# A change to a kernel

A Trainium2 kernel in Tile. Each change is traced through the code before it is run; then its result is given, and at the end why.

## The kernel

This version passes the check below.

~~~python
from contextlib import ExitStack
import concourse.bass as bass
import concourse.tile as tile
from concourse.ap import dram_disjoint_views
from concourse import mybir
from concourse.masks import make_identity
from concourse._compat import with_exitstack
F32 = mybir.dt.float32
U32 = mybir.dt.uint32
BF16 = mybir.dt.bfloat16
AF = mybir.ActivationFunctionType
ALU = mybir.AluOpType
AX = mybir.AxisListType
PSUM = bass.MemoryType.PSUM
DRAM = bass.MemoryType.DRAM
P = 128
TOPK = 4
PER = P - 2
BIG = float(2**23)
@with_exitstack
def kernel_body(
    ctx: ExitStack,
    tc: tile.TileContext,
    x: bass.AP,
    adjT: bass.AP,
    l0_w1: bass.AP,
    l0_b1: bass.AP,
    l0_w2: bass.AP,
    l0_b2: bass.AP,
    l1_w: bass.AP,
    l1_a: bass.AP,
    l2_ws: bass.AP,
    l2_wn: bass.AP,
    l3_k: bass.AP,
    l3_b: bass.AP,
    out: bass.AP,
):
    nc = tc.nc
    N, D = x.shape
    assert D == P
    T = -(-N // P)
    TAIL = N - (T - 1) * P
    KBS = [(k0, min(512, N - k0)) for k0 in range(0, N, 512)]
    NKB = len(KBS)
    GROUPS = [(t, min(t + 4, T)) for t in range(0, T, 4)]
    L0_RES = 5
    TAIL_RES = 6
    def width(t):
        return TAIL if t == T - 1 else P
    def cols(t):
        return slice(t * P, t * P + width(t))
    consts = ctx.enter_context(tc.tile_pool(name="consts", bufs=1))
    keep = ctx.enter_context(tc.tile_pool(name="keep", bufs=1))
    small = ctx.enter_context(tc.tile_pool(name="small", bufs=2))
    lay = ctx.enter_context(tc.tile_pool(name="lay", bufs=1))
    big = ctx.enter_context(tc.tile_pool(name="big", bufs=4))
    dram = ctx.enter_context(tc.tile_pool(name="dram", bufs=1, space=DRAM))
    ps_s = ctx.enter_context(tc.tile_pool(name="ps_s", bufs=2, space=PSUM))
    ps_a = ctx.enter_context(tc.tile_pool(name="ps_a", bufs=1, space=PSUM))
    ident = consts.tile([P, P], F32, name="ident")
    make_identity(nc, ident)
    ones = consts.tile([P, P], F32, name="ones")
    nc.vector.memset(ones, 1.0)
    ln_eps = consts.tile([P, 1], F32, name="ln_eps")
    nc.vector.memset(ln_eps, 1e-5)
    d2_eps = consts.tile([P, 1], F32, name="d2_eps")
    nc.vector.memset(d2_eps, 1e-10)
    xs = keep.tile([P, T, D], F32, name="xs")
    nc.vector.memset(xs[:, T - 1, :], 0.0)
    nc.scalar.dma_start(xs[:, : T - 1, :], x[: (T - 1) * P, :].rearrange("(t p) f -> p t f", p=P))
    nc.scalar.dma_start(xs[:TAIL, T - 1, :], x[(T - 1) * P :, :])
    def load_w(name, w):
        t = consts.tile([P, P], F32, name=name)
        nc.scalar.dma_start(t, w)
        return t
    def load_b(name, b):
        t = consts.tile([P, P], F32, name=name)
        nc.scalar.dma_start(t, bass.AP(tensor=b.tensor, offset=b.offset, ap=[[0, P], [1, P]]))
        return t
    w1, w2 = load_w("w1", l0_w1), load_w("w2", l0_w2)
    wg = load_w("wg", l1_w)
    ws, wn = load_w("ws", l2_ws), load_w("wn", l2_wn)
    w3 = load_w("w3", l3_k)
    b1, b2, b3 = load_b("b1", l0_b1), load_b("b2", l0_b2), load_b("b3", l3_b)
    a_nat = consts.tile([P, 2], F32, name="a_nat")
    with nc.allow_non_contiguous_dma(reason="256 elements"):
        nc.scalar.dma_start(
            a_nat, bass.AP(tensor=l1_a.tensor, offset=l1_a.offset, ap=[[1, P], [P, 2]])
        )
    ident_b = consts.tile([P, P], BF16, name="ident_b")
    nc.vector.tensor_copy(ident_b, ident)
    ones_b = consts.tile([P, P], BF16, name="ones_b")
    nc.vector.memset(ones_b, 1.0)
    node_id = consts.tile([P, T], F32, name="node_id")
    nc.gpsimd.iota(node_id, [[P, T]], base=0, channel_multiplier=1, allow_small_or_imprecise_dtypes=True)
    starts = consts.tile([P, T - 1], F32, name="starts")
    nc.gpsimd.iota(starts, [[PER, T - 1]], base=PER, channel_multiplier=0, allow_small_or_imprecise_dtypes=True)
    zero = consts.tile([P, 2 * T], F32, name="zero")
    nc.vector.memset(zero, 0.0)
    tri = consts.tile([P, P], F32, name="tri")
    nc.gpsimd.affine_select(
        out=tri, in_=ones, pattern=[[-1, P]], compare_op=ALU.is_ge, fill=0.0, base=0, channel_multiplier=1
    )
    pick = ident[:, 0:2]
    one_b = ones_b[:, 0:1]
    order_d = dram.tile([P * T, 2], F32, name="order_d")
    nowhere = consts.tile([P, T, 2], F32, name="nowhere")
    nc.vector.memset(nowhere[:, :, 0:1], 1e6)
    nc.vector.memset(nowhere[:, :, 1:2], -1e5)
    nc.scalar.dma_start(order_d.rearrange("(p t) c -> p t c", t=T), nowhere)
    table = dram.tile([P * T, N + 1], F32, name="table")
    turn = [0]
    def evacuate(dst, src):
        turn[0] ^= 1
        if turn[0]:
            nc.vector.tensor_copy(dst, src)
        else:
            nc.scalar.copy(dst, src)
    def pin(ins):
        return tc.keep_in_program_order(ins)
    def acc(b):
        return ps_a.tile([P, 512], F32, name=f"acc{b}")
    def span(g):
        return slice(GROUPS[g][0] * P, min(GROUPS[g][1] * P, N))
    def layernorm_relu(dst, g):
        t0, t1 = GROUPS[g]
        n = t1 - t0
        st = small.tile([P, 4, 6], F32, name="ln_st")
        mv = small.tile([P, 4, 2], F32, name="ln_mv")
        rs = small.tile([P, 4], F32, name="ln_rs")
        for t in range(t0, t1):
            nc.vector.bn_stats(st[:, t - t0, :], xs[:, t, :])
            nc.vector.bn_aggr(mv[:, t - t0, :], st[:, t - t0, :])
        root = nc.scalar.activation(rs[:, :n], mv[:, :n, 1], AF.Sqrt, bias=ln_eps)
        nc.vector.reciprocal(rs[:, :n], rs[:, :n])
        for t in range(t0, t1):
            nc.vector.tensor_scalar(
                dst[:, t, :],
                xs[:, t, :],
                mv[:, t - t0, 0:1],
                rs[:, t - t0 : t - t0 + 1],
                op0=ALU.subtract,
                op1=ALU.mult,
            )
        nc.scalar.activation(dst[:, t0:t1, :], dst[:, t0:t1, :], AF.Relu)
        return root
    def scale_nodes(dst, src, v, t0, t1):
        nc.vector.tensor_tensor(
            dst[:, t0:t1, :],
            src[:, t0:t1, :],
            v[:, t0:t1, None].to_broadcast([P, t1 - t0, D]),
            ALU.mult,
        )
    def inv_sqrt(name, v):
        r = small.tile([P, T], F32, name=name + "_s")
        nc.scalar.activation(r, v, AF.Sqrt)
        d = keep.tile([P, T], F32, name=name)
        nc.vector.reciprocal(d, r)
        return d
    def transposed(dst, src, g):
        t0, t1 = GROUPS[g]
        p = ps_s.tile([P, 512], F32, name="ps")
        for t in range(t0, t1):
            o = (t - t0) * P
            nc.tensor.transpose(
                p[:, o : o + width(t)], src[: width(t), t, :], ident[: width(t), : width(t)]
            )
        evacuate(dst[:, span(g)], p[:, : span(g).stop - span(g).start])
    def node_product(srcT, w, g, use):
        t0, t1 = GROUPS[g]
        p = ps_s.tile([P, 4, P], F32, name="ps")
        for t in range(t0, t1):
            if w is None:
                nc.tensor.transpose(p[: width(t), t - t0, :], srcT[:, cols(t)], ident)
            else:
                nc.tensor.matmul(
                    p[: width(t), t - t0, :], srcT[:, cols(t)], w, start=True, stop=True
                )
        for t in range(t0, t1):
            use(t, p[: width(t), t - t0, :])
    resident = {}
    pools = {}
    def chunk(i):
        if i in resident:
            return resident[i]
        if i >= T - pools["n"]:
            c = resident[i] = pools["res"].tile([P, N], F32, name=f"res{i}")
        else:
            c = big.tile([P, N + 1], F32, name="chunk", tag="big")
        pin(nc.sync.dma_start(c[: width(i), :N], adjT[i * P : i * P + width(i), :]))
        return c
    def aggregate(y, done, more=None, closed=True):
        out = [acc(b) for b in range(NKB)]
        last = T - pools["n"]
        def product(i, b):
            k0, n = KBS[b]
            w = width(i)
            nc.tensor.matmul(
                out[b][:, :n],
                y[:w, i, :],
                chunk(i)[:w, k0 : k0 + n],
                start=(i == 0),
                stop=(i == T - 1 and closed),
            )
        for i in range(last):
            if more is not None:
                more(i)
            resident[i] = chunk(i)
            for b in range(NKB):
                product(i, b)
            del resident[i]
            if i % 2 and last + i // 2 < T:
                chunk(last + i // 2)
        if more is not None:
            for i in range(last, T):
                more(i)
        for b in range(NKB):
            for i in range(last, T):
                product(i, b)
            if b:
                done(b - 1, out)
        done(NKB - 1, out)
    NG = len(GROUPS)
    degs = keep.tile([P, T], F32, name="degs")
    nc.vector.memset(degs, 1.0)
    l0 = ExitStack()
    res = l0.enter_context(tc.tile_pool(name="l0_res", bufs=1))
    pools.update(res=res, n=L0_RES)
    part = lay.tile([P, N], F32, name="part", tag="U")
    for i in range(T):
        c = chunk(i)
        w = width(i)
        if i == 0:
            nc.vector.tensor_copy(part, c[:, :N])
        else:
            nc.vector.tensor_tensor(part[:w, :], part[:w, :], c[:w, :N], ALU.add)
    pd = ps_s.tile([P, 512], F32, name="ps")
    for t in range(T):
        nc.tensor.matmul(
            pd[: width(t), t : t + 1], part[:, cols(t)], ones[:, :1], start=True, stop=True
        )
    nc.vector.tensor_copy(degs[:, : T - 1], pd[:, : T - 1])
    nc.vector.tensor_copy(degs[:TAIL, T - 1 :], pd[:TAIL, T - 1 : T])
    dinv = inv_sqrt("dinv", degs)
    h0 = lay.tile([P, T, D], F32, name="h0", tag="H")
    for g in range(NG):
        layernorm_relu(h0, g)
    nc.gpsimd.tensor_tensor(xs, xs, b2[:, None, :].to_broadcast([P, T, D]), ALU.add)
    y1 = lay.tile([P, T, D], F32, name="y1", tag="Y")
    for t0, t1 in GROUPS:
        scale_nodes(y1, h0, dinv, t0, t1)
    uT = lay.tile([P, N], F32, name="u1T", tag="U")
    z = lay.tile([P, T, D], F32, name="z", tag="Z")
    zT = lay.tile([P, N], F32, name="zT", tag="T")
    sq = keep.tile([P, T, 1], F32, name="sq")
    parts = res.tile([P, T, 3], BF16, name="parts")
    rest = res.tile([P, T, 2], F32, name="rest")
    sq_rows = res.tile([3, N], BF16, name="sq_rows")
    nc.vector.memset(z[:, T - 1, :], 0.0)
    def make_z(t, p):
        w = width(t)
        nc.vector.scalar_tensor_tensor(
            z[:w, t, :], p, dinv[:w, t : t + 1], b1[:w, :], op0=ALU.mult, op1=ALU.add
        )
    def to_z(g, s1):
        t0, t1 = GROUPS[g]
        k0, n = KBS[g]
        evacuate(uT[:, k0 : k0 + n], s1[g][:, :n])
        node_product(uT, w1, g, make_z)
        zv = z[:, t0:t1, :]
        nc.vector.scalar_tensor_tensor(zv, zv, 0.1, zv, op0=ALU.mult, op1=ALU.max)
        for t in range(t0, t1):
            junk = small.tile([P, D], F32, name="junk")
            nc.scalar.activation(junk, z[:, t, :], AF.Square, accum_out=sq[:, t, :])
        transposed(zT, z, g)
        r0, r1, r2 = sq[:, t0:t1, :], rest[:, t0:t1, 0:1], rest[:, t0:t1, 1:2]
        b0, b1_, b2_ = (parts[:, t0:t1, c : c + 1] for c in range(3))
        nc.vector.tensor_scalar(b0, r0, -0.5, None, op0=ALU.mult)
        nc.vector.scalar_tensor_tensor(r1, r0, -0.5, b0, op0=ALU.mult, op1=ALU.subtract)
        nc.vector.tensor_copy(b1_, r1)
        nc.vector.tensor_tensor(r2, r1, b1_, ALU.subtract)
        nc.vector.tensor_copy(b2_, r2)
        p = ps_s.tile([P, 512], F32, name="ps")
        for t in range(t0, t1):
            o = (t - t0) * P
            w = width(t)
            nc.tensor.matmul(
                p[:3, o : o + w], parts[:w, t, :], ident_b[:w, :w], start=True, stop=True
            )
        evacuate(sq_rows[:, span(g)], p[:3, : span(g).stop - span(g).start])
    aggregate(y1, to_z)
    wgT = consts.tile([P, P], F32, name="wgT")
    wga = consts.tile([P, 2], F32, name="wga")
    rep = consts.tile([P, P], F32, name="rep")
    p = ps_s.tile([P, 512], F32, name="ps")
    pin(nc.tensor.transpose(p[:, :P], wg, ident))
    nc.vector.tensor_copy(wgT, p[:, :P])
    p = ps_s.tile([P, 512], F32, name="ps")
    nc.tensor.matmul(p[:, :2], wgT, a_nat, start=True, stop=True)
    nc.vector.tensor_copy(wga, p[:, :2])
    nc.vector.tensor_scalar(rep, ones, wga[:, 1:2], None, op0=ALU.mult)
    top_v = keep.tile([P, T, 8], F32, name="top_v")
    top_i = keep.tile([P, T, 8], U32, name="top_i")
    strips = []
    nc.vector.memset(top_v[:, T - 1, :], 0.0)
    for t in range(T):
        w = width(t)
        s = big.tile([P, N + 1], F32, name="strip", tag="big")[:, :N]
        zz = [acc(b) for b in range(NKB)]
        for b, (k0, n) in enumerate(KBS):
            mm = nc.tensor.matmul(
                zz[b][:w, :n], zT[:, cols(t)], zT[:, k0 : k0 + n], start=True, stop=False
            )
            if t == 1 and b == 0:
                pin(mm)
        for b, (k0, n) in enumerate(KBS):
            nc.tensor.matmul(
                zz[b][:w, :n], ones_b[:3, :w], sq_rows[:, k0 : k0 + n], start=False, stop=True
            )
            nc.scalar.copy(s[:w, k0 : k0 + n], zz[b][:w, :n])
        strips.append(s)
        nc.vector.max(top_v[:w, t, :], s[:w, :])
        if t < T - 2:
            nc.vector.max_index(top_i[:w, t, :], top_v[:w, t, :], s[:w, :])
    def find_last(t):
        w = width(t)
        pin(nc.vector.max_index(top_i[:w, t, :], top_v[:w, t, :], strips[t][:w, :]))
    sim = keep.tile([P, T, TOPK], F32, name="sim")
    pin(
        nc.vector.scalar_tensor_tensor(
            sim, top_v[:, :, :TOPK], -2.0, sq.to_broadcast([P, T, TOPK]), op0=ALU.mult, op1=ALU.add
        )
    )
    pin(nc.vector.tensor_scalar(sim, sim, 0.0, None, op0=ALU.max))
    nc.scalar.activation(sim, sim, AF.Sqrt, bias=d2_eps)
    nc.scalar.activation(sim, sim, AF.Exp, scale=-0.5)
    find_last(T - 2)
    deg2 = small.tile([P, T, 1], F32, name="deg2")
    pin(nc.vector.tensor_reduce(deg2, sim, AX.X, ALU.add))
    deg2s = small.tile([P, T], F32, name="deg2s")
    pin(nc.vector.tensor_tensor(deg2s, deg2[:, :, 0], degs, ALU.add))
    dinv2 = inv_sqrt("dinv2", deg2s)
    y2 = lay.tile([P, T, D], F32, name="y2", tag="Y")
    ydr = dram.tile([N, D], F32, name="ydr")
    for t0, t1 in ((0, T // 2), (T // 2, T)):
        for t in range(t0, t1):
            if t % 2:
                nc.scalar.mul(y2[:, t, :], h0[:, t, :], dinv2[:, t : t + 1])
            else:
                nc.vector.tensor_scalar(
                    y2[:, t, :], h0[:, t, :], dinv2[:, t : t + 1], None, op0=ALU.mult
                )
        e = min(t1, T - 1)
        nc.scalar.dma_start(
            ydr[t0 * P : e * P, :].rearrange("(t p) f -> p t f", p=P), y2[:, t0:e, :]
        )
    nc.scalar.dma_start(ydr[(T - 1) * P :, :], y2[:TAIL, T - 1, :])
    find_last(T - 1)
    near = lay.tile([P, T, D], F32, name="near", tag="Z")
    def add_near(t, late=False):
        w = width(t)
        for k in range(TOPK):
            g = res.tile([P, D], F32, name="gath", bufs=24)
            nc.gpsimd.indirect_dma_start(
                out=g[:w, :],
                out_offset=None,
                in_=ydr[:, :],
                in_offset=bass.IndirectOffsetOnAxis(ap=top_i[:w, t, k : k + 1], axis=0),
            )
            if k == 0:
                first_term = nc.vector.tensor_scalar(
                    near[:w, t, :], g[:w, :], sim[:w, t, :1], None, op0=ALU.mult
                )
                if late:
                    pin(first_term)
            else:
                nc.vector.scalar_tensor_tensor(
                    near[:w, t, :],
                    g[:w, :],
                    sim[:w, t, k : k + 1],
                    near[:w, t, :],
                    op0=ALU.mult,
                    op1=ALU.add,
                )
    def vec(name, n=T, dt=F32):
        return keep.tile([P, n], dt, name=name)
    u2T = lay.tile([P, N], F32, name="u2T", tag="U")
    h1 = lay.tile([P, T, D], F32, name="h1", tag="H")
    hT = lay.tile([P, N], F32, name="h1T", tag="T")
    row_all = lay.tile([P, N], F32, name="row_all", tag="Y")
    r_nat, c_nat = vec("r_nat"), vec("c_nat")
    nc.vector.memset(r_nat[:, T - 1 :], 0.0)
    nc.vector.memset(c_nat[:, T - 1 :], 0.0)
    r_max = vec("r_max", NG)
    def add_l0(t, p):
        w = width(t)
        nc.vector.scalar_tensor_tensor(
            xs[:w, t, :], p, dinv2[:w, t : t + 1], xs[:w, t, :], op0=ALU.mult, op1=ALU.add
        )
    def to_h1(g, s2):
        t0, t1 = GROUPS[g]
        k0, n = KBS[g]
        for t in range(t0, t1):
            w = width(t)
            o = (t - t0) * P
            mm = nc.tensor.matmul(
                s2[g][:, o : o + w],
                near[:w, t, :],
                ident[:w, :w],
                start=False,
                stop=(t == t1 - 1),
            )
            if t == t0:
                tc.keep_in_program_order(mm)
        evacuate(u2T[:, k0 : k0 + n], s2[g][:, :n])
        node_product(u2T, w2, g, add_l0)
        return layernorm_relu(h1, g)
    def terms(g):
        t0, t1 = GROUPS[g]
        k0, n = KBS[g]
        transposed(hT, h1, g)
        p = ps_s.tile([P, 512], F32, name="ps")
        nc.tensor.matmul(p[:, :n], rep, hT[:, k0 : k0 + n], start=True, stop=True)
        nc.scalar.copy(row_all[:, k0 : k0 + n], p[:, :n])
        p = ps_s.tile([P, 512], F32, name="ps")
        for t in range(t0, t1):
            w = width(t)
            o = t - t0
            nc.tensor.matmul(p[:w, o : o + 1], hT[:, cols(t)], wga[:, 0:1], start=True, stop=True)
        dg = small.tile([P, 512], F32, name="dg")
        for a, e, w in ((t0, min(t1, T - 1), P), (max(t0, T - 1), t1, TAIL)):
            if a >= e:
                continue
            nc.vector.tensor_copy(c_nat[:w, a:e], p[:w, a - t0 : e - t0])
            m = slice(a * P, a * P + (e - a) * w)
            dv = dg[:w, : (e - a) * w].rearrange("p (t k) -> p t k", k=w)
            nc.vector.tensor_tensor(
                dv,
                row_all[:w, m].rearrange("p (t k) -> p t k", k=w),
                ident[:w, None, :w].to_broadcast([w, e - a, w]),
                ALU.mult,
            )
            nc.vector.tensor_reduce(r_nat[:w, a:e], dv, AX.X, ALU.add)
        nc.vector.tensor_reduce(r_max[:, g : g + 1], row_all[:, k0 : k0 + n], AX.X, ALU.max)
    roots = []
    def done_l0(g, s2):
        if g >= NG - 2:
            terms(g - 1)
        roots.append(to_h1(g, s2))
        if 0 < g < NG - 2:
            terms(g - 1)
        for late in {1: (3,), 3: (4,), 4: (5,)}.get(g, ()):
            for t in range(*GROUPS[late]):
                add_near(t, late=True)
    for t in range(GROUPS[2][1]):
        add_near(t)
    aggregate(y2, done_l0, closed=False)
    terms(NG - 1)
    root = roots[-1]
    with tc.issue_after(root.ins):
        tables = nc.scalar.preload_act_table_set("natural_log_exp_and_others")
    l0.close()
    pools.clear()
    resident.clear()
    l1 = ExitStack()
    row = l1.enter_context(tc.tile_pool(name="l1_row", bufs=4))
    flags = l1.enter_context(tc.tile_pool(name="l1_flags", bufs=3))
    spare = l1.enter_context(tc.tile_pool(name="l1_spare", bufs=1))
    def rowtile(name):
        return row.tile([P, N + 1], F32, name=name, tag="row")
    rmax, cmax = vec("rmax", 1), vec("cmax", 1)
    nc.vector.tensor_reduce(rmax, r_max, AX.X, ALU.max)
    c_hi = vec("c_hi", 1)
    nc.vector.tensor_reduce(c_hi, c_nat[:, : T - 1], AX.X, ALU.max)
    nc.vector.tensor_tensor(c_hi[:TAIL], c_hi[:TAIL], c_nat[:TAIL, T - 1 :], ALU.max)
    p = ps_s.tile([P, 512], F32, name="ps")
    nc.tensor.matmul(p[:, :P], c_hi.to_broadcast([P, P]), ident, start=True, stop=True)
    nc.vector.tensor_reduce(cmax, p[:, :P], AX.X, ALU.max)
    cmx = vec("cmx", 1)
    nc.vector.tensor_scalar(cmx, cmax, rmax, -1.0, op0=ALU.add, op1=ALU.mult)
    r_n, c_n = vec("r_n"), vec("c_n")
    nc.vector.tensor_scalar(r_n, r_nat, rmax, None, op0=ALU.subtract)
    nc.vector.tensor_scalar(c_n, c_nat, rmax, None, op0=ALU.add)
    w_n, s_n, sig = vec("w_n"), vec("s_n"), vec("sig")
    c99, hb = vec("c99"), vec("hb")
    nc.vector.tensor_scalar(c99, c_n, 0.99, None, op0=ALU.mult)
    nc.vector.tensor_scalar(hb, c_n, 0.0, -0.495, op0=ALU.max, op1=ALU.mult)
    with tc.issue_after(tables.ins):
        nc.scalar.activation(w_n, r_n, AF.Exp, scale=0.01)
        nc.scalar.activation(s_n, c_n, AF.Exp, scale=0.99)
        last_exp = nc.scalar.activation(sig, hb, AF.Exp)
    sg = lay.tile([P, N], BF16, name="sg", tag="H")
    signs = vec("signs")
    nc.vector.memset(signs[:, T - 1 :], 0.0)
    cnt = [acc(b) for b in range(NKB)]
    tot = [ps_s.tile([P, 512], F32, name="ps") for _ in range(2)]
    for t in range(T):
        w = width(t)
        rt = r_nat[:w, t : t + 1]
        a, e = t * P, t * P + w
        mk = flags.tile([P, N], BF16, name="mask")
        if a:
            nc.vector.tensor_scalar(mk[:w, :a], row_all[:w, :a], rt, None, op0=ALU.is_lt)
        if e < N:
            nc.vector.tensor_scalar(mk[:w, e:], row_all[:w, e:], rt, None, op0=ALU.is_le)
        eq = small.tile([P, P], F32, name="eq")
        nc.vector.scalar_tensor_tensor(
            eq[:w, :w], row_all[:w, a:e], rt, tri[:w, :w], op0=ALU.is_equal, op1=ALU.mult
        )
        nc.vector.scalar_tensor_tensor(
            mk[:w, a:e], row_all[:w, a:e], rt, eq[:w, :w], op0=ALU.is_le, op1=ALU.subtract
        )
        for b, (k0, n) in enumerate(KBS):
            nc.tensor.matmul(
                cnt[b][:1, :n],
                one_b[:w, :],
                mk[:w, k0 : k0 + n],
                start=(t == 0),
                stop=(t == T - 1),
            )
        with tc.issue_after(last_exp.ins):
            nc.scalar.activation(
                sg[:w, :],
                row_all[:w, :],
                AF.Sign,
                bias=c_nat[:w, t : t + 1],
                accum_out=signs[:w, t : t + 1],
            )
        if t % 2:
            c = rowtile("chunk")
        else:
            c = big.tile([P, N + 1], F32, name="chunk", tag="big")
        pin(nc.sync.dma_start(c[:w, :N], adjT[t * P : t * P + w, :]))
        for b, (k0, n) in enumerate(KBS):
            g = 32 * (b % 4)
            nc.tensor.matmul(
                tot[b // 4][g : g + 32, :n],
                w_n[:w, t : t + 1].to_broadcast([w, 32]),
                c[:w, k0 : k0 + n],
                start=(t == 0),
                stop=(t == T - 1),
            )
    cnt_row = lay.tile([P, N], F32, name="cnt_row", tag="U")
    for b, (k0, n) in enumerate(KBS):
        evacuate(cnt_row[:1, k0 : k0 + n], cnt[b][:1, :n])
    cn = acc(0)
    for t in range(T):
        nc.tensor.transpose(cn[: width(t), t : t + 1], cnt_row[:1, cols(t)], ident[:1, :1])
    def places(q, n):
        ge = spare.tile([P, T, n, T - 1], F32, name="ge", tag="spare")
        nc.vector.tensor_tensor(
            ge,
            q[:, :, :, None].to_broadcast([P, T, n, T - 1]),
            starts[:, None, None, :].to_broadcast([P, T, n, T - 1]),
            ALU.is_ge,
        )
        qt = small.tile([P, T, n], F32, name="qt")
        nc.vector.tensor_reduce(qt, ge, AX.X, ALU.add)
        return qt
    rank = keep.tile([P, T, 1], F32, name="rank")
    nc.vector.memset(rank[:, T - 1 :, :], 0.0)
    nc.vector.tensor_copy(rank[:, : T - 1, 0], cn[:, : T - 1])
    nc.vector.tensor_copy(rank[:TAIL, T - 1 :, 0], cn[:TAIL, T - 1 : T])
    qt = places(rank, 1)
    at = keep.tile([P, T, 1], F32, name="at")
    nc.vector.scalar_tensor_tensor(at, rank, 22.0, zero[:, :T, None], op0=ALU.mult, op1=ALU.add)
    nc.vector.scalar_tensor_tensor(at, qt, 1.0 - 22.0 * PER, at, op0=ALU.mult, op1=ALU.add)
    to_u = vec("to_u", dt=U32)
    to_ins = nc.vector.tensor_scalar(to_u, at[:, :, 0], 2.0 * T, None, op0=ALU.add)
    pay = keep.tile([P, T, 2], F32, name="pay")
    nc.vector.tensor_copy(pay[:, :, 0], node_id)
    nc.vector.tensor_copy(pay[:, :, 1], r_n)
    apart = dram_disjoint_views(order_d[:, :], T)
    for t in range(T):
        w = width(t)
        nc.gpsimd.indirect_dma_start(
            out=apart[t],
            out_offset=bass.IndirectOffsetOnAxis(ap=to_u[:w, t : t + 1], axis=0),
            in_=pay[:w, t, :],
            in_offset=None,
        )
    srt = keep.tile([P, T, 2], F32, name="srt")
    nc.scalar.dma_start(srt, order_d.rearrange("(p t) c -> p t c", t=T))
    moving = []
    def row_place():
        m = big.tile([P, N + 1], F32, name="mov", tag="big")
        moving.append(m)
        return m
    def fetch(t):
        m = moving[t] if t < len(moving) else row_place()
        if t:
            pin(nc.vector.memset(m[:, N : N + 1], 0.0))
        nc.gpsimd.indirect_dma_start(
            out=m[:, :N],
            out_offset=None,
            in_=adjT[:, :],
            in_offset=bass.IndirectOffsetOnAxis(ap=src_u[:, t : t + 1], axis=0),
            bounds_check=N - 1,
            oob_is_err=False,
        )
    first = row_place()
    tots = spare.tile([P, 1024], F32, name="tots", tag="spare")
    for g, p0, p1 in ((0, 0, 128), (1, 0, 32 * (NKB - 5)), (1, 32 * (NKB - 5), 32 * (NKB - 4))):
        n = KBS[4 * g + p0 // 32][1]
        x0 = tots[p0:p1, 512 * g : 512 * g + n]
        nc.scalar.copy(x0, tot[g][p0:p1, :n])
        nc.vector.scalar_tensor_tensor(x0, x0, 0.0, x0, op0=ALU.is_equal, op1=ALU.add)
    nc.vector.memset(first[0:1, :N], 0.0)
    nc.vector.memset(first[:, N : N + 1], 0.0)
    nc.vector.memset(first[0:1, N : N + 1], 1.0)
    for b, (k0, n) in enumerate(KBS):
        g = 32 * (b % 4)
        (nc.scalar, nc.sync)[b % 2].dma_start(
            first[1:2, k0 : k0 + n],
            tots[g : g + 1, 512 * (b // 4) : 512 * (b // 4) + n],
        )
    src_u = vec("src_u", dt=U32)
    nc.vector.tensor_copy(src_u, srt[:, :, 0])
    for t in range(3):
        fetch(t)
    wk = vec("wk")
    nc.vector.scalar_tensor_tensor(wk, degs, 0.0, w_n, op0=ALU.not_equal, op1=ALU.mult)
    rs = srt[:, :, 1]
    pw, nw, kn = vec("pw"), vec("nw"), vec("kn")
    nc.scalar.activation(pw, rs, AF.Exp)
    nc.scalar.activation(nw, rs, AF.Exp, scale=0.01)
    nc.vector.tensor_scalar(kn, rs, cmx, None, op0=ALU.max)
    nc.scalar.activation(kn, kn, AF.Exp, scale=-0.99)
    nc.vector.tensor_scalar(pw, pw, pick[:, 0:1], None, op0=ALU.add)
    nc.vector.tensor_scalar(nw, nw, -1.0, pick[:, 1:2], op0=ALU.mult, op1=ALU.add)
    wt = lay.tile([P, T, P], F32, name="wt", tag="U")
    for t0, t1 in GROUPS:
        p = acc(1 + t0 // 4 % 5)
        for t in range(t0, t1):
            o = (t - t0) * P
            nc.tensor.matmul(
                p[:, o : o + P],
                kn[:, t : t + 1].to_broadcast([P, P]),
                ident,
                start=True,
                stop=True,
            )
        for t in range(t0, t1):
            o = (t - t0) * P
            nc.scalar.activation(
                wt[:, t, :],
                p[:, o : o + P],
                AF.Relu,
                scale=pw[:, t : t + 1],
                bias=nw[:, t : t + 1],
            )
    nc.vector.tensor_copy(wt[:, :, 0], pw)
    nc.vector.tensor_copy(wt[:, :, 1], nw)
    xw = lay.tile([P, T, D], F32, name="xw", tag="Z")
    def keep_xw(t, p):
        nc.vector.tensor_copy(xw[: width(t), t, :], p)
    for g in range(NG):
        node_product(hT, wg, g, keep_xw)
    EKBS = KBS[:-1] + [(KBS[-1][0], KBS[-1][1] + 1)]
    nc.sync.dma_start(table[:2, :], moving[0][:2, :])
    for t in range(T):
        if t + 3 < T:
            fetch(t + 3)
        o = rowtile("knots")
        for b, (k0, n) in enumerate(EKBS):
            p = acc(b)
            nc.tensor.matmul(
                p[:, :n], wt[:, t, :], moving[t][:, k0 : k0 + n], start=True, stop=True
            )
            one, two = (nc.vector.tensor_copy, nc.scalar.copy)[:: 1 if (t + b) % 2 else -1]
            if t < T - 1:
                one(moving[t + 1][:2, k0 : k0 + n], p[:2, :n])
            two(o[:, k0 : k0 + n], p[:, :n])
        s0 = 0 if t else 2
        nc.sync.dma_start(table[t * P + s0 : (t + 1) * P, :], o[s0:, :])
    q = keep.tile([P, T, 2], F32, name="q")
    with tc.issue_after(to_ins.ins):
        nc.vector.tensor_scalar(q[:, :, 0], signs, 0.5, N / 2 - 0.25, op0=ALU.mult, op1=ALU.add)
        nc.vector.tensor_scalar(q[:, :, 0], q[:, :, 0], BIG, None, op0=ALU.add)
        nc.vector.tensor_scalar(q[:, :, 0], q[:, :, 0], -BIG, None, op0=ALU.add)
        nc.vector.tensor_scalar(q[:, :, 1], q[:, :, 0], -1.0, None, op0=ALU.add)
        qt = places(q, 2)
        nc.vector.scalar_tensor_tensor(q, qt, 2.0, q, op0=ALU.mult, op1=ALU.add)
        hi_u, lo_u = vec("hi_u", dt=U32), vec("lo_u", dt=U32)
        nc.vector.tensor_scalar(hi_u, q[:, :, 0], 2.0, None, op0=ALU.add)
        nc.vector.tensor_scalar(lo_u, q[:, :, 1], 2.0, None, op0=ALU.add)
        nc.vector.tensor_scalar(row_all, row_all, rmax, 0.99, op0=ALU.subtract, op1=ALU.mult)
    l1.close()
    l1 = ExitStack()
    fin = l1.enter_context(tc.tile_pool(name="l1_fin", bufs=1))
    py = [acc(b) for b in range(NKB)]
    for ta in range(0, T, 2):
        pair = list(range(ta, min(ta + 2, T)))
        n2 = len(pair)
        rows = []
        v = small.tile([P, 2, 5], F32, name="lam")
        if width(pair[-1]) < P:
            nc.vector.memset(v, 1.0)
        for x_, t in enumerate(pair):
            w = width(t)
            lo = big.tile([P, N + 1], F32, name="lo", tag="big")
            hi = fin.tile([P, N + 1], F32, name="hi", bufs=4)
            for dst, idx in ((lo, lo_u), (hi, hi_u)):
                nc.gpsimd.indirect_dma_start(
                    out=dst[:w, :],
                    out_offset=None,
                    in_=table[:, :],
                    in_offset=bass.IndirectOffsetOnAxis(ap=idx[:w, t : t + 1], axis=0),
                )
            e_lo, e_hi = lo[:w, N : N + 1], hi[:w, N : N + 1]
            nc.vector.tensor_tensor(v[:w, x_, 0:1], e_hi, e_lo, ALU.subtract)
            nc.vector.tensor_tensor(v[:w, x_, 1:2], s_n[:w, t : t + 1], e_lo, ALU.subtract)
            rows.append((lo, hi))
        d, up, lam, kap, sc = (v[:, :n2, c : c + 1] for c in range(5))
        nc.vector.tensor_scalar(d, d, 1e-37, None, op0=ALU.max)
        nc.vector.reciprocal(d, d)
        nc.vector.tensor_tensor(lam, up, d, ALU.mult)
        nc.vector.tensor_scalar(lam, lam, 1e-25, 1.0, op0=ALU.max, op1=ALU.min)
        nc.vector.reciprocal(kap, lam)
        nc.vector.tensor_scalar(kap, kap, -1.0, None, op0=ALU.add)
        nc.vector.tensor_tensor(sc, lam, sig[:, ta : ta + n2, None], ALU.mult)
        for x_, t in enumerate(pair):
            w = width(t)
            lo, hi = rows[x_]
            num = hi[:w, :N]
            if t % 3 == 2:
                top = lay.tile([P, N], F32, name="topT", tag="T")[:w, :]
            else:
                top = fin.tile([P, N], F32, name="top", bufs=2)[:w, :]
            nc.vector.scalar_tensor_tensor(
                num, lo[:w, :N], v[:w, x_, 3:4], num, op0=ALU.mult, op1=ALU.add
            )
            nc.scalar.activation(num, num, AF.Ln, scale=v[:w, x_, 4:5])
            if t % 4 == 0:
                nc.vector.tensor_scalar(
                    top, row_all[:w, :], c99[:w, t : t + 1], 0.0, op0=ALU.add, op1=ALU.max
                )
            else:
                nc.scalar.activation(top, row_all[:w, :], AF.Relu, bias=c99[:w, t : t + 1])
            nc.vector.tensor_tensor(top, top, num, ALU.subtract)
            nc.scalar.activation(top, top, AF.Exp, bias=hb[:w, t : t + 1])
            for b, (k0, n) in enumerate(KBS):
                nc.tensor.matmul(
                    py[b][:, :n],
                    xw[:w, t, :],
                    top[:, k0 : k0 + n],
                    start=(t == 0),
                    stop=(t == T - 1),
                )
    l1.close()
    tl = ctx.enter_context(ExitStack())
    pools.update(res=tl.enter_context(tc.tile_pool(name="t_res", bufs=1)), n=TAIL_RES)
    yT = lay.tile([P, N], F32, name="yT", tag="U")
    attended = lay.tile([P, T, D], F32, name="attended", tag="Y")
    for b, (k0, n) in enumerate(KBS):
        evacuate(yT[:, k0 : k0 + n], py[b][:, :n])
    def attend(t, p):
        w = width(t)
        nc.vector.tensor_scalar(attended[:w, t, :], p, wk[:w, t : t + 1], None, op0=ALU.mult)
    def ahead(step, lead):
        def more(i):
            if i == 0:
                for g in range(min(lead + 1, NG)):
                    step(g)
            elif i % 4 == 0 and i // 4 + lead < NG:
                step(i // 4 + lead)
        return more
    rdeg = keep.tile([P, T], F32, name="rdeg")
    nc.vector.tensor_scalar(rdeg, degs, 1.0, None, op0=ALU.max)
    nc.vector.reciprocal(rdeg, rdeg)
    u3T = lay.tile([P, N], F32, name="u3T", tag="U")
    h2 = lay.tile([P, T, D], F32, name="h2", tag="H")
    h2T = lay.tile([P, N], F32, name="h2T", tag="T")
    def add_x(t, p):
        w = width(t)
        nc.vector.tensor_tensor(xs[:w, t, :], p, xs[:w, t, :], ALU.add)
    def to_h2(g, s3):
        k0, n = KBS[g]
        evacuate(u3T[:, k0 : k0 + n], s3[g][:, :n])
        node_product(u3T, None, g, add_x)
        layernorm_relu(h2, g)
    aggregate(attended, to_h2, ahead(lambda g: node_product(yT, None, g, attend), 1))
    def own(i):
        if i % 2 == 0 and 4 <= i < 4 + 2 * NG:
            g = (i - 4) // 2
            transposed(h2T, h2, g)
            node_product(h2T, ws, g, add_x)
    u4T = lay.tile([P, N], F32, name="u4T", tag="U")
    h3 = lay.tile([P, T, D], F32, name="h3", tag="Y")
    def add_l2(t, p):
        w = width(t)
        nc.vector.scalar_tensor_tensor(
            xs[:w, t, :], p, rdeg[:w, t : t + 1], xs[:w, t, :], op0=ALU.mult, op1=ALU.add
        )
    def to_h3(g, s4):
        k0, n = KBS[g]
        evacuate(u4T[:, k0 : k0 + n], s4[g][:, :n])
        node_product(u4T, wn, g, add_l2)
        layernorm_relu(h3, g)
    aggregate(h2, to_h3, own)
    u5T = lay.tile([P, N], F32, name="u5T", tag="Z")
    def add_l3(t, p):
        w = width(t)
        r = small.tile([P, D], F32, name="l3")
        nc.vector.tensor_tensor(r[:w, :], p, b3[:w, :], ALU.add)
        nc.vector.scalar_tensor_tensor(
            xs[:w, t, :], r[:w, :], 0.0, xs[:w, t, :], op0=ALU.max, op1=ALU.add
        )
        if t == T - 1:
            nc.sync.dma_start(out[t * P :, :], xs[:w, t, :])
        if t % 4 == 3 or t == T - 2:
            t0 = t - t % 4
            nc.sync.dma_start(
                out[t0 * P : (t + 1) * P, :].rearrange("(t p) f -> p t f", p=P),
                xs[:, t0 : t + 1, :],
            )
    def to_out(g, s5):
        k0, n = KBS[g]
        evacuate(u5T[:, k0 : k0 + n], s5[g][:, :n])
        node_product(u5T, w3, g, add_l3)
    aggregate(h3, to_out)
_INS = [
    "x",
    "adj",
    "L0_gnn_W1",
    "L0_gnn_b1",
    "L0_gnn_W2",
    "L0_gnn_b2",
    "L1_gnn_W",
    "L1_gnn_a",
    "L2_gnn_W_self",
    "L2_gnn_W_neigh",
    "L3_gnn_kernel",
    "L3_gnn_bias",
]
def kernel(**inputs):
    import numpy as _np
    import concourse.bacc as _bacc
    import concourse.tile as _tile
    from concourse import mybir as _mybir
    from concourse.bass_utils import run_bass_kernel_spmd as _run
    nc = _bacc.Bacc("TRN2", target_bir_lowering=False, num_devices=1)
    arrays, args = {}, []
    for name in _INS:
        a = _np.asarray(inputs[name])
        a = _np.ascontiguousarray(a.T if name == "adj" else a)
        arrays[f"in_{name}_dram"] = a
        args.append(
            nc.dram_tensor(
                f"in_{name}_dram", a.shape, _mybir.dt.from_np(a.dtype), kind="ExternalInput"
            ).ap()
        )
    o = nc.dram_tensor(
        "out_0_dram", tuple(inputs["x"].shape), _mybir.dt.float32, kind="ExternalOutput"
    ).ap()
    with _tile.TileContext(nc) as tc:
        kernel_body(tc, *args, o)
    r = _run(nc, [arrays], core_ids=[0])
    return r.results[0]["out_0_dram"]
~~~

## The check

Each version is built for the chip and then run in the instruction-level simulator with its race detector on. The run must end, and the outputs must be finite and agree with the reference within bounds. A version can fail by a data race, a semaphore race, a deadlock, NaN or inf, wrong values, a read of memory that it has not written, or a refusal by the build. The simulator fills memory that was never written with NaN and refuses most reads of bytes that still belong to an earlier tile. Tile gives a tile its slot at its first write; tiles of one tag take their slots in the order in which the code first writes them, while other ready work may be reordered; a deadlock over slots is found when the kernel is built.

## Change 1, to the kernel above

~~~diff
--- before.py
+++ after.py
@@ -226,21 +226,39 @@
     l0 = ExitStack()
     res = l0.enter_context(tc.tile_pool(name="l0_res", bufs=1))
     pools.update(res=res, n=L0_RES)
-    part = lay.tile([P, N], F32, name="part", tag="U")
+    sums = [ps_s.tile([P, 512], F32, name="ps") for _ in range(2)]
     for i in range(T):
         c = chunk(i)
         w = width(i)
-        if i == 0:
-            nc.vector.tensor_copy(part, c[:, :N])
-        else:
-            nc.vector.tensor_tensor(part[:w, :], part[:w, :], c[:w, :N], ALU.add)
-    pd = ps_s.tile([P, 512], F32, name="ps")
-    for t in range(T):
-        nc.tensor.matmul(
-            pd[: width(t), t : t + 1], part[:, cols(t)], ones[:, :1], start=True, stop=True
-        )
-    nc.vector.tensor_copy(degs[:, : T - 1], pd[:, : T - 1])
-    nc.vector.tensor_copy(degs[:TAIL, T - 1 :], pd[:TAIL, T - 1 : T])
+        for b, (k0, n) in enumerate(KBS):
+            g = 32 * (b % 4)
+            nc.tensor.matmul(
+                sums[b // 4][g : g + 32, :n],
+                ones[:w, :32],
+                c[:w, k0 : k0 + n],
+                start=(i == 0),
+                stop=(i == T - 1),
+            )
+    sum_rows = res.tile([P, 1024], F32, name="sum_rows")
+    for half, p0, p1 in ((0, 0, 128), (1, 0, 32 * (NKB - 5)), (1, 32 * (NKB - 5), 32 * (NKB - 4))):
+        n = KBS[4 * half + p0 // 32][1]
+        evacuate(sum_rows[p0:p1, 512 * half : 512 * half + n], sums[half][p0:p1, :n])
+    pd = [acc(j) for j in range(4)]
+    for b, (t0, t1) in enumerate(GROUPS):
+        j = b % 4
+        for t in range(t0, t1):
+            o = 512 * (b // 4) + P * (t % 4)
+            nc.tensor.matmul(
+                pd[j][: width(t), t : t + 1],
+                sum_rows[32 * j : 32 * j + 1, o : o + width(t)],
+                ones[32 * j : 32 * j + 1, :1],
+                start=True,
+                stop=True,
+            )
+    for b, (t0, t1) in enumerate(GROUPS):
+        e = min(t1, T - 1)
+        evacuate(degs[:, t0:e], pd[b % 4][:, t0:e])
+    evacuate(degs[:TAIL, T - 1 :], pd[(NG - 1) % 4][:TAIL, T - 1 : T])
     dinv = inv_sqrt("dinv", degs)
     h0 = lay.tile([P, T, D], F32, name="h0", tag="H")
     for g in range(NG):
~~~

### Trace

1. The diff is one hunk with five parts.
- Removed: `part` (tag "U"), its VectorE adds and the single `pd` in tag "ps".
- `sums`: two `[P, 512]` tiles in `ps_s` (tag "ps", 2 slots), fed by matmuls `ones[:w, :32]` × chunk, output at partition `32 * (b % 4)`.
- `sum_rows`: new `[P, 1024]` F32 tile in `l0_res`, filled by three `evacuate` calls.
- `pd`: tags `acc0`..`acc3` of `ps_a`, written by matmuls with one contraction row at partition `32 * j`.
- `degs`: filled by seven `evacuate` calls, alternating VectorE and ScalarE.

2. Sizes. N is not printed. The slice `32 * (NKB - 5)` is empty for NKB = 5. For NKB = 7 the six remaining banks would not hold `acc0`..`acc6` beside two "ps" slots. So NKB = 6 and NG = 6. The constant 22.0 in `at`, beside `order_d` viewed with `t=T`, gives T = 22. Then 2688 < N ≤ 2816, and `PER * T` = 2772 is a likely further bound. GROUPS are (0,4), (4,8), (8,12), (12,16), (16,20), (20,22). `KBS[5]` = (2560, 128 + TAIL).

3. Do the accumulation groups in `sums` clear each other? On trip i = 0, b = 0..3 write `sums[0]` partitions 0-31, 32-63, 64-95 and 96-127. Then b = 4, 5 write `sums[1]` partitions 0-31 and 32-63. Each has `start=True`. The Trainium skill, "PSUM — Partial Sum Buffer", states that a first matmul clears bits only over the bank × the quadrants it writes, and that groups in different quadrants of a bank are independent. Each group has M = 32 and exactly one quadrant. Trips 1..21 add, and trip 21 contracts TAIL rows with `ones[:TAIL, :32]`. All six matmuls start their operands at partition 0, so they are one row tile and differ only in column tile, which may share a bank.

4. Slots. `sums[0]` and `sums[1]` take both "ps" slots. They are released after the three evacuations, and those depend only on chunk loads. The next "ps" tile is in `node_product` inside `to_z`. That comes later in the code and is first written later. Chunks 0..16 rotate through the 4 "big" slots. Each slot is freed by the six matmuls that now read it in place of the removed adds. Chunks 17..21 are resident. No cycle forms. `pd` holds `acc0`..`acc3` until the `degs` copies. The `aggregate` matmuls need `y1`, which needs `dinv`, which needs those same copies, so the slot wait adds nothing new.

5. Evacuation of `sums`. The triple (0, 0, 128) gives n = `KBS[0][1]` = 512 and copies all of `sums[0]`, fully written. The triple (1, 0, 32) gives n = `KBS[4][1]` = 512. The triple (1, 32, 64) gives `KBS[4 + 1]`, n = 128 + TAIL, copied to `sum_rows[32:64, 512:640+TAIL]`. Only written PSUM columns are read. The second and third copies run on different engines in one bank, but in different quadrants, and both read one tile that Tile tracks by bank.

6. Reads of `sum_rows`. Here `o = 512 * (b // 4) + 128 * (t % 4)`.
- b = 0, t = 0: row 0, columns 0:128, nodes 0..127.
- b = 3, t = 14: row 96, columns 256:384, nodes 1536 + 256 = 1792 = 14·128.
- b = 4, t = 19: row 0, columns 896:1024, nodes 2048 + 384 = 19·128.
- b = 5, t = 21: j = 1, row 32, columns 640:640+TAIL, which ends exactly at the edge written in step 5.

The output is `sum_rows_row.T @ 1`, shape `[w, 1]`: the column sum of `adjT`, the same quantity the old code formed.

7. Is the operand at partition 96 legal? The Trainium skill, "TensorE: Matmul & The Clock Gate", gives the row tile from where both operands start, at 0/32/64/96. Both `sum_rows[32j:32j+1]` and `ones[32j:32j+1, :1]` start at 32j. `ones` is memset on all 128 partitions. The output starts at partition 0, and all operands are F32 in SBUF. The same page mentions a quadrant 3 bug in its bus table, while it also reports four row tiles measured working. A refusal is therefore possible, but the printed lines do not show one.

8. Do two row tiles write one bank? The danger is two TensorE writes from different row tiles into the same bank, which queue order does not cover. Row tile j writes only `pd[j]`. `pd[0]` gets b = 0 and b = 4, both from row 0. `pd[1]` gets b = 1 and b = 5, both from row 32. `pd[2]` and `pd[3]` get one group each. The four are separate live tiles, hence separate banks. The neighbours on TensorE also need a look. The earlier `sums` matmuls write the "ps" banks. The later `aggregate` matmuls reuse the `acc` banks as new tiles, after the release that follows the `degs` copies. Repeated `start=True` in one bank clears bits and leaves data, and nothing accumulates there, so earlier columns survive.

9. `degs`. For b = 0..4 the copies take `pd[b % 4][:, t0:t1]`, full-width columns written in step 6. For b = 5, e = 21, so column 20 of `pd[1]` is copied. The last copy takes `pd[5 % 4 = 1][:TAIL, 21:22]`, the only rows written there. Rows TAIL..127 of column 21 keep the memset 1.0, so `Sqrt` and `reciprocal` stay finite. `pd[1]` is read at b = 1, at b = 5 and in the tail copy, and the last two go to opposite engines. These are same-bank accesses within one tile, which Tile serializes.

10. Space. `l0_res` grows by 1024·4 = 4096 B per partition. Removing `part` frees nothing, since `wt` keeps tag "U" at T·128·4, and `uT` now becomes its first tile. Take N ≈ 2708 and T = 22.
- `lay`: H, Y and Z at 11264 each, U at 11264 (`wt`), T at 10832, total 55888.
- `big`: 4·10836 = 43344.
- `keep`: `xs` 11264 plus about 5000 of small vectors.
- `consts`: about 7500.
- `small`: about 8500.
- Common total: about 131500.
- `l0_res`: 5·10832 + 5416 + 24·512 + about 320 + 4096 ≈ 76280.

The sum is near 207800 against ≈208 KiB = 212992. The margin is about 5 KiB. It cannot be formed to the byte, because N and the padding are not printed. At N = 2772 the row-sized tiles add about 256 B each over 10 tiles, roughly 2.7 KiB, which still fits. A second bound comes from `l1_fin` in the passing version: 4·10836 + 2·10832 ≈ 65000, smaller than `l0_res`, so it proves nothing. `l0_res` remains the tightest phase.

11. Side effects. There are ten new `evacuate` calls, so the `turn` parity for later calls is unchanged. Summation moves to fp32 matmuls with ones, a different order of the same adds. `wk` tests `degs != 0`, and a zero column still sums to an exact 0.

12. Weighing. No fault follows from the printed lines. The remaining risks are a build refusal, either for space with about 5 KiB of estimated margin or for the row tile at partition 96. The riskiest new access is the row-tiled write into PSUM. It is closed by `pd = [acc(j) for j in range(4)]` with `j = b % 4` choosing both the row and the bank. The version is expected to pass.

Verdict before the run: it passes the check (chance of passing: 72 in 100).

### Result

The version passed the check. It also gave the right result on a Trainium2 chip.

## Why change 1 passed

A near version failed with a data race:

~~~text
PsumBankConflict: PSUM bank conflict (core 0): PE WRITE(acc0_318) and the earlier PE WRITE(acc0_318) both use PSUM bank 2, partitions 0-31, and nothing orders them: the earlier instruction is PE instruction #136 and engine PE is only synchronized with PE instructions through #130. PSUM collision: two Tensor Engine matmuls from different row tiles (stationary operands at SBUF partitions 0 and 32, tiling mode 32x128) write the same PSUM bank quadrant (partitions 0-127 and 0-127) without ordering. The PE array runs different row tiles of one tiling mode concurrently; on trn2 this is NRT error 1004 (PSUM_COLLISION) at 4 or more fp32 columns per matmul and silently wrong sums at 1-2 columns.
[cut]
~~~

From that version to this one:

~~~diff
--- before.py
+++ after.py
@@ -244,18 +244,20 @@
         n = KBS[4 * half + p0 // 32][1]
         evacuate(sum_rows[p0:p1, 512 * half : 512 * half + n], sums[half][p0:p1, :n])
-    pd = acc(0)
-    for t in range(T):
-        b = t // 4
-        g = 32 * (b % 4)
-        o = 512 * (b // 4) + P * (t % 4)
-        nc.tensor.matmul(
-            pd[: width(t), t : t + 1],
-            sum_rows[g : g + 1, o : o + width(t)],
-            ones[g : g + 1, :1],
-            start=True,
-            stop=True,
-        )
-    nc.vector.tensor_copy(degs[:, : T - 1], pd[:, : T - 1])
-    nc.vector.tensor_copy(degs[:TAIL, T - 1 :], pd[:TAIL, T - 1 : T])
+    pd = [acc(j) for j in range(4)]
+    for b, (t0, t1) in enumerate(GROUPS):
+        j = b % 4
+        for t in range(t0, t1):
+            o = 512 * (b // 4) + P * (t % 4)
+            nc.tensor.matmul(
+                pd[j][: width(t), t : t + 1],
+                sum_rows[32 * j : 32 * j + 1, o : o + width(t)],
+                ones[32 * j : 32 * j + 1, :1],
+                start=True,
+                stop=True,
+            )
+    for b, (t0, t1) in enumerate(GROUPS):
+        e = min(t1, T - 1)
+        evacuate(degs[:, t0:e], pd[b % 4][:, t0:e])
+    evacuate(degs[:TAIL, T - 1 :], pd[(NG - 1) % 4][:TAIL, T - 1 : T])
     dinv = inv_sqrt("dinv", degs)
     h0 = lay.tile([P, T, D], F32, name="h0", tag="H")
~~~

The riskiest place is the set of single-row matmuls that turn `sum_rows` back into columns. Their operands start at partition `32 * j`, so they form four row tiles. The deciding rule stands both in the message and in the Trainium skill, "PSUM — Partial Sum Buffer": different row tiles of one tiling mode may not write one bank × quadrant without ordering, and by the message they run concurrently.

The near version had `pd = acc(0)` and read `sum_rows[g : g + 1, ...]` with `g = 32 * (b % 4)`. All four row tiles therefore wrote one bank. The message names two TensorE writes to `acc0_318` in bank 2, with stationary operands at partitions 0 and 32; the pair is likely at the step from t = 3 to t = 4. Each matmul writes one column, the case in which the message gives silently wrong sums on trn2 (not run).

Here `pd = [acc(j) for j in range(4)]` and `j = b % 4` choose row and bank together. `pd[0]` receives b = 0 and 4, both from row 0, and `pd[1]` receives b = 1 and 5, both from row 32.

The `sums` matmuls share banks safely: `ones[:w, :32]` and the chunk always start at partition 0, and each accumulation group owns one quadrant.

The trace in hindsight. Step 8 decided it, by pairing each row tile with its own `acc` bank, the hazard that the near version's message reports. One figure in step 10 is false: "`consts`: about 7500". Fourteen F32 `[P, P]` tiles give 7168 B, two BF16 ones 512 B and the small tiles 548 B, 8228 B before padding. Step 10 rested on a guess, N ≈ 2708, and step 2 inferred NKB = 6 and T = 22 from constants. The build settles the space doubt. The build and the chip run settle the doubt of step 7 about operands at partition 96.

To carry over. When a change adds matmuls whose operands start at different partitions among 0, 32, 64 and 96, list the PSUM bank and quadrant that each start partition writes, and check that no two row tiles of one tiling mode share one without an ordering.
